# A change to a kernel

A Trainium2 kernel in raw Bass. Each change is traced through the code before it is run; then its result is given, and at the end why.

## The inputs

The reference program's inputs, by name, type and shape:

~~~text
L0_attn_a_x: float32 [1, 2048, 128]
L0_attn_a_W_qkv: float32 [128, 384]
L0_attn_a_q_scale: float32 [128]
L0_attn_a_k_scale: float32 [128]
L0_attn_a_W_out: float32 [128, 128]
L0_attn_b_key_w: float32 [128, 128]
L0_attn_b_key_b: float32 [128]
L0_attn_b_vq_w: float32 [256, 128]
L0_attn_b_out_w: float32 [128, 128]
L0_attn_b_out_b: float32 [128]
L0_ffn_W_r: float32 [128, 128]
L0_ffn_W_k: float32 [128, 128]
L0_ffn_W_v: float32 [128, 128]
L0_ffn_mu_r: float32 [128]
L0_ffn_mu_k: float32 [128]
L1_attn_a_Wq: float32 [128, 128]
L1_attn_a_Wk: float32 [128, 128]
L1_attn_a_Wv: float32 [128, 128]
L1_attn_a_Wo: float32 [128, 128]
L1_attn_a_gn_w: float32 [128]
L1_attn_a_gn_b: float32 [128]
L1_attn_b_Wq: float32 [128, 128]
L1_attn_b_Wk: float32 [128, 128]
L1_attn_b_Wv: float32 [128, 128]
L1_attn_b_Wo: float32 [128, 128]
L1_attn_b_gamma: float32 [128]
L1_attn_b_beta: float32 [128]
L1_attn_b_Wg1: float32 [128, 8]
L1_attn_b_Wg2: float32 [8, 128]
L1_ffn_gate_w: float32 [128, 8]
L1_ffn_w1: float32 [8, 128, 512]
L1_ffn_w2: float32 [8, 512, 128]
L1_ffn_w3: float32 [8, 128, 512]
~~~

## The kernel

This version passes the check below. Parts that the changes do not touch are left out, as marked.

~~~python
import concourse.bass as bass
from concourse import mybir
from contextlib import ExitStack
FP32 = mybir.dt.float32
BF16 = mybir.dt.bfloat16
FP16 = mybir.dt.float16
U32 = mybir.dt.uint32
ACT = mybir.ActivationFunctionType
ALU = mybir.AluOpType
AX = mybir.AxisListType
T = 2048
D = 128
H = 16
HD = D // H
P = 128
NT = T // P
CH = 512
NC = T // CH
TPC = CH // P
E = 8
F = 512
NF = F // P
TOP = 2
ST = TOP * NT + E - 1
PARTS = 3
PRODUCTS = [(0, 0), (1, 0), (2, 0), (0, 1), (1, 1), (0, 2)]
PAIRS = H // 2
MROW = len(PRODUCTS) * HD
KROWS = MROW + PARTS
ONE = 2.0 ** 15
WHOLE = 2.0 ** 11
GH = 4
NG = H // GH
NEG = -1.0e30
MASKED = -1.0e38
C_IDENT = 0
C_PICK = C_IDENT + P
C_HEAD = C_PICK + HD * P
C_RET = C_HEAD + P
# ... lines 40 to 47 stand in the diff
           ("rq", D), ("rk", D), ("rv", D), ("ro", D), ("lq", D), ("lk", D), ("lv", D), ("lo", D), ("lg1", HD),
           ("gate", E)]
VECTORS = ["key_b", "mu_r", "mu_k", "gn_w", "gn_b", "gamma", "beta"]
LOADS = 1 + len(WEIGHTS) + len(VECTORS)
def build(nc, io):
    ctx = ExitStack()
    with ctx:
        def sb(name, shape, dt=FP32):
            return ctx.enter_context(nc.sbuf_tensor(name, shape, dt))
        stage_sems = []
        def sem(name):
            stage_sems.append(nc.alloc_semaphore(name=name))
            return stage_sems[-1]
        def end_stage():
            with nc.Block() as block:
                @block.gpsimd
                def _(pool):
                    nc.clear_and_free_semaphores(stage_sems)
            stage_sems.clear()
        x = sb("x", [P, NT, D])
        xn = sb("xn", [P, NT, D])
# ... lines 69 to 75 stand in the diff
        w["lg2"] = sb("w_lg2", [HD, D])
        vec = sb("vec", [P, len(VECTORS)])
        col = {name: vec[:, i:i + 1] for i, name in enumerate(VECTORS)}
        out_bias = sb("out_bias", [P, D])
        w1 = sb("w1", [P, E, F])
        w3 = sb("w3", [P, E, F])
        w2 = sb("w2", [P, E, NF, D])
        stats = sb("stats", [P, 2 * NT, 6])
        small = sb("small", [P, 10, 2 * NT])
        neghalf = sb("neghalf", [P, NT])
        arena = sb("arena", [P, 24 * 1024 + 8])
        ps = ctx.enter_context(nc.psum_tensor("ps", [P, 8, CH], FP32))
        ident = cst[:, C_IDENT:C_IDENT + P]
        pick = cst[:, C_PICK:C_PICK + HD * P].rearrange("p (e m) -> p e m", e=HD)
        head_mean = cst[:, C_HEAD:C_HEAD + P]
# ... lines 91 to 98 stand in the diff
        moe_loaded = ctx.enter_context(nc.semaphore("moe_loaded"))
        class Chain:
            def __init__(self, eng, s):
                self.eng, self.s, self.n = eng, s, 0
            def __call__(self, ins):
                self.n += 1
                ins.then_inc(self.s, 1)
                self.eng.wait_ge(self.s, self.n)
        class Norm:
            def __init__(self, name, src, dst, n, eps, banks=(0, 1)):
                self.src, self.dst, self.n, self.eps, self.banks = src, dst, n, eps, banks
# ... lines 110 to 115 left out
            def vector(self, dve, after=lambda g: None):
# ... lines 117 to 129 left out
                for g in range(n // 4):
                    dve.wait_ge(self.rstd_ready, g + 1)
                    for t in range(4 * g, 4 * g + 4):
                        ins = nc.vector.tensor_scalar(self.dst[:, t, :], self.src[:, t, :], small[:, 0, t:t + 1],
# ... lines 134 to 141 left out
            def tensor(self, pe, groups=None):
                for g in groups or range(self.n // 4):
# ... lines 144 to 146 left out
                    for i in range(4):
                        ins = nc.tensor.transpose(ps[:, self.banks[g % 2], i * P:(i + 1) * P],
                                                  self.dst[:, 4 * g + i, :], ident)
# ... lines 150 to 155 left out
            for t in tiles:
                ins = nc.vector.bn_stats(stats[:, t, :], src[:, t, :])
            return ins
        def x_statistics(dve, added, c):
            if c >= 0:
                dve.wait_ge(added, c + 1)
# ... lines 162 to 236 stand in the diff
                    if sj == GH:
# ... lines 238 to 250 stand in the diff
            Qs, Ks = (arena[:, i * QK:(i + 1) * QK].bitcast(FP16).rearrange("p (n t) -> p n t", n=PAIRS) for i in (0, 1))
            at = 2 * QK
            parts = arena[:, at:at + 3 * 2 * CH].bitcast(FP16).rearrange("p (b s r t) -> p b s r t", b=2, s=2, r=PARTS)
            at += 3 * 2 * CH
            probs = arena[:, at:at + 2 * GH * CH].rearrange("p (b j q) -> p b j q", b=2, j=GH)
            rest = arena[:, at:at + 2 * 2 * CH].rearrange("p (b s t) -> p b s t", b=2, s=2)
            at += 2 * GH * CH
            osb = arena[:, at:at + 2 * CH].rearrange("p (b q) -> p b q", b=2)
# ... lines 259 to 261 left out
            with ExitStack() as mem:
                def own(name, shape, dt=FP32):
                    return mem.enter_context(nc.sbuf_tensor(name, shape, dt))
                rec = own("rec", [P, 2, TPC, GH])
                mpart = own("mpart", [P, GH, TPC, NC])
                negmax = own("negmax", [P, 2, GH, TPC])
                mwide = own("mwide", [P, GH, P // GH], FP16)
                mparts = mwide[:, :, 0:PARTS * TPC].rearrange("p j (r t) -> p j r t", r=PARTS)
                mrow = own("mrow", [P, P], FP16)
                ident16 = own("ident16", [P, P], FP16)
                srow = own("srow", [P, 2, D])
                scol = own("scol", [P, 2])
                smax = own("smax", [P, 2])
                srec = own("srec", [P, 2])
                spread = own("spread", [P, 2])
# ... lines 277 to 287 stand in the diff
                x_bias = sem("a_x_bias")
                x_normed = sem("a_x_normed")
                x_turned = sem("a_x_turned")
                x_out = sem("a_x_out")
                projected = sem("a_projected")
                qk_out = sem("a_qk_out")
# ... lines 294 to 307 left out
                with nc.Block() as block:
                    @block.sync
                    def _(sp):
                        for c in range(NC):
                            sp.dma_start(x[:, c * TPC:(c + 1) * TPC, :],
                                         io["x"].rearrange("a (t p) d -> p (a t) d", p=P)[:, c * TPC:(c + 1) * TPC, :]).then_inc(x_loaded[c], 16)
# ... lines 314 to 328 stand in the diff
                        sp.dma_start(out_bias[:], io["out_b"].rearrange("(a n) -> a n", a=1).to_broadcast([P, D])).then_inc(loaded, 16)
                        for i, name in enumerate(VECTORS):
                            sp.dma_start(vec[:, i:i + 1], io[name].rearrange("(n a) -> n a", a=1)).then_inc(loaded, 16)
                        def store(c):
                            row = PAIRS * CH
                            for s in (0, 1):
                                r = 0
                                for n in (3, 2, 1):
                                    for side in (0, 1):
                                        half = slice(side * P // 2, (side + 1) * P // 2)
                                        if s == 0:
# ... lines 340 to 355 stand in the diff
                            stack(c)
                        sp.wait_ge(loaded, 16 * LOADS)
                    @block.gpsimd
                    def _(pool):
                        def x_power(c):
                            pool.wait_ge(x_var, c + 1)
# ... lines 362 to 364 left out
                        def qk_power(c):
                            pool.wait_ge(qk_var, c + 1)
                            for s in (0, 1):
                                o = slice(s * TPC, (s + 1) * TPC)
# ... lines 369 to 375 left out
                        for half in vg:
                            nc.gpsimd.memset(half[:, :, :, HD:HD + 1], 1.0)
                            nc.gpsimd.memset(half[:, :, :, HD + 1:P // GH], 0.0)
                    @block.vector
                    def _(dve):
                        link = Chain(dve, link_sem)
                        def variance(st, sm, eps, half, ready):
# ... lines 383 to 388 left out
                            nc.vector.tensor_scalar(mean, mean, half, None, ALU.mult)
                            link(nc.vector.tensor_scalar(m2, m2, 1.0 / D, eps, ALU.mult, ALU.add))
                            nc.vector.scalar_tensor_tensor(out=var, in0=sq, scalar=0.25, in1=m2, op0=ALU.mult,
                                                           op1=ALU.add).then_inc(ready, 1)
# ... lines 393 to 424 left out
                        def scales():
                            dve.wait_ge(scales_loaded, 64)
                            link(nc.vector.scalar_tensor_tensor(out=srow[:], in0=srow[:], scalar=-1.0, in1=srow[:], op0=ALU.mult, op1=ALU.max))
                            link(nc.vector.tensor_reduce(out=smax[:], in_=srow[:], axis=AX.X, op=ALU.max))
# ... lines 429 to 431 left out
                            link(nc.vector.reciprocal(srec[:], smax[:]))
                            nc.vector.scalar_tensor_tensor(out=spread[:], in0=scol[:], scalar=WHOLE, in1=srec[:], op0=ALU.mult,
                                                           op1=ALU.mult).then_inc(scaled, 1)
                        nc.vector.memset(neghalf[:], -0.5)
                        nc.vector.memset(xt[:, 0:1], 0.0)
                        x_variance(0)
# ... lines 438 to 445 stand in the diff
                        qk_variance(0)
                        qk_variance(1)
                        qk_normalise(0)
                        qk_variance(2)
                        qk_normalise(1)
                        dve.wait_ge(scaled, 1)
# ... lines 452 to 463 left out
                    def _(pe):
                        def turn_x(c):
# ... lines 466 to 468 left out
                            for t in range(TPC):
                                ins = nc.tensor.transpose(ps[:, c % 2, t * P:(t + 1) * P], xn[:, c * TPC + t, :], ident)
# ... lines 471 to 481 left out
                        def turn_qk(c):
                            for s in (0, 1):
# ... lines 484 to 486 left out
                                for t in range(TPC):
                                    ins = nc.tensor.transpose(ps[:, 6 + s, t * P:(t + 1) * P], qk[:, c, s, t, :], ident)
# ... lines 489 to 504 left out
                    def _(act):
# ... lines 506 to 514 left out
                        def take_qkv(c):
                            for i in (0, 1):
                                act.wait_ge(projected, 2 * c + i + 1)
                                two = ps[:, 2 + 2 * i:4 + 2 * i, :]
                                t = slice(2 * i, 2 * i + 2)
# ... lines 520 to 556 left out
                STEPS = [(g, c) for c in range(NC) for g in (0, 1)] + [(g, c) for c in reversed(range(NC)) for g in (2, 3)]
                NS = len(STEPS)
                UNIT = [(k, kt, max(0, (kt - c * TPC) * P)) for k, (_, c) in enumerate(STEPS) for kt in range(TPC * (c + 1))]
                u0 = [next(u for u, unit in enumerate(UNIT) if unit[0] == k) for k in range(NS)] + [len(UNIT)]
                MAXIMA = [(k, t, n, kc, CH if kc < c else (t + 1) * P) for k, (_, c) in enumerate(STEPS)
                          for t in range(TPC) for n in (0, 1) for kc in range(c + 1)]
                m0 = [next(m for m, item in enumerate(MAXIMA) if item[0] == k) for k in range(NS)] + [len(MAXIMA)]
                PLAN = attention_order(STEPS, UNIT, u0, MAXIMA, m0)
                RING = {(p[0], p[1]): m for m, p in enumerate(p for p in PLAN if p[0] in ("max", "turn max", "turn values"))}
# ... lines 566 to 576 left out
                ST, O, RB = 3, 3, 4
                with nc.Block() as block:
                    @block.sync
                    def _(sp):
                        for k, (g, c) in enumerate(STEPS):
                            sp.wait_ge(ring_read, RING["turn max", k] + 1)
                            for j in range(GH):
                                row = 64 * (j % 2) + MROW
                                sp.dma_start(Qs[row:row + PARTS, 2 * g + j // 2, c * CH:(c + 1) * CH],
                                             mrow[j * P // GH:j * P // GH + PARTS * TPC, :]).then_inc(max_set, 16)
                            sp.wait_ge(max_set, 16 * GH * (k + 1))
                    @block.gpsimd
                    def _(pool):
                        n = 0
                        def link(ins):
                            nonlocal n
# ... lines 593 to 595 left out
                        for k in range(NS):
                            m, r1 = negmax[:, 0], negmax[:, 1]
                            pool.wait_ge(max_made, k + 1)
                            if k >= 1:
                                pool.wait_ge(ring_ready, RING["turn max", k - 1] + 1)
# ... lines 601 to 606 left out
                    def _(dve):
                        for what, n, *_ in PLAN:
                            if what not in ("max", "turn max", "turn values"):
                                continue
                            m = RING[what, n]
                            bank = RB + 2 * (m % 2)
                            dve.wait_ge(ring_ready, m + 1)
                            if what == "max":
                                k, t, pl, kc, width = MAXIMA[n]
                                nc.vector.tensor_reduce(out=mpart[:, 2 * pl:2 * pl + 2, t, kc], in_=ps[:, bank:bank + 2, 0:width],
                                                        axis=AX.X, op=ALU.max).then_inc(ring_read, 1)
                                if n + 1 == m0[k + 1]:
# ... lines 619 to 621 left out
                                    nc.vector.tensor_reduce(out=negmax[:, 0], in_=mpart[:, :, :, 0:kc + 1],
                                                            axis=AX.X, op=ALU.max, negate=True).then_inc(max_made, 1)
                                    dve.wait_ge(max_made, k + 1)
                            if what == "turn max":
                                if n >= 1:
                                    dve.wait_ge(max_set, 16 * GH * n)
                                nc.vector.tensor_copy(mrow[:], ps[:, bank, 0:P // 2].bitcast(FP16)).then_inc(ring_read, 1)
                            if what == "turn values":
                                g, c = STEPS[n]
                                o = ps[:, bank, :].rearrange("p (t j m) -> p t j m", t=TPC, j=GH)
                                nc.vector.reciprocal(rec[:, n % 2], o[:, :, :, HD]).then_inc(keep_link, 1)
                                dve.wait_ge(keep_link, n + 1)
                                nc.vector.tensor_tensor(
                                    ctxt[:, c * TPC:(c + 1) * TPC, g * GH * HD:(g + 1) * GH * HD].rearrange("p t (j d) -> p t j d", j=GH),
                                    o[:, :, :, 0:HD],
                                    rec[:, n % 2].rearrange("p t (j a) -> p t j a", a=1).to_broadcast([P, TPC, GH, HD]),
                                    ALU.mult).then_inc(ring_read, 1)
                    @block.tensor
                    def _(pe):
                        def free_slot(what, n):
                            m = RING[what, n]
                            if m >= 2:
                                pe.wait_ge(ring_read, m - 1)
# ... lines 645 to 650 stand in the diff
                            if n == m0[k]:
                                pe.wait_ge(stacked[c], 64)
                            bank = free_slot("max", n)
                            for side in (0, 1):
                                ins = nc.tensor.matmul(ps[:, bank + side, 0:width],
                                                       rows(Qs, side, 2 * g + pl, (c * TPC + t) * P, (c * TPC + t + 1) * P),
# ... lines 657 to 663 stand in the diff
                            g, c = STEPS[k]
                            n = GH * u + j
                            if kt == 0 and j == 0:
                                pe.wait_ge(max_set, 16 * GH * (k + 1))
                            if n >= ST:
                                pe.wait_ge(exp_done, n - ST + 1)
                            diagonal = kt >= c * TPC
# ... lines 671 to 677 stand in the diff
                            g, c = STEPS[k]
                            pe.wait_ge(exp_done, GH * (u + 1))
                            if kt == 0 and k >= 1:
                                pe.wait_ge(o_out, k)
                            for j in range(GH):
                                ins = nc.tensor.matmul(ps[32 * j:32 * j + 32, O, off:CH], vg[kt // (NT // 2)][:, kt % (NT // 2), g * GH + j, :],
                                                       probs[:, u % 2, j, off:CH], start=kt == 0, stop=u + 1 == u0[k + 1])
                            ins.then_inc(pv_done, 1)
                        for what, n, *j in PLAN:
                            if what == "max":
                                scores_for_max(n)
                            if what == "scores":
                                scores(n, j[0])
                            if what == "values":
                                values(n)
                            if what == "turn max":
                                pe.wait_ge(max_split, n + 1)
                                bank = free_slot(what, n)
                                nc.tensor.transpose(ps[:, bank, 0:P // 2].bitcast(FP16),
                                                    mwide[:].rearrange("p j m -> p (j m)"), ident16[:]).then_inc(ring_ready, 1)
                            if what == "turn values":
                                pe.wait_ge(o_out, n + 1)
                                bank = free_slot(what, n)
                                for t in range(TPC):
                                    ins = nc.tensor.transpose(ps[:, bank, t * P:(t + 1) * P], osb[:, n % 2, t * P:(t + 1) * P], ident)
                                ins.then_inc(ring_ready, 1)
                    @block.scalar
                    def _(act):
                        for what, n, *j in PLAN:
                            if what == "scores":
                                k, kt, off = UNIT[n]
                                if n >= 2 and j[0] == 0:
                                    act.wait_ge(pv_done, n - 1)
                                act.wait_ge(st_ready, GH * n + j[0] + 1)
                                nc.scalar.activation(probs[:, n % 2, j[0], off:CH], ps[:, (GH * n + j[0]) % ST, off:CH],
                                                     ACT.Exp, scale=exp_scale[:, 0:1]).then_inc(exp_done, 1)
                            if what == "values":
                                k = UNIT[n][0]
                                if n + 1 == u0[k + 1]:
                                    act.wait_ge(pv_done, n + 1)
                                    if k >= 2:
                                        act.wait_ge(ring_ready, RING["turn values", k - 2] + 1)
                                    nc.scalar.copy(osb[:, k % 2, :], ps[:, O, :]).then_inc(o_out, 1)
                project_out("a_out", ctxt, w["wout"], None)
        def project_out(name, src, weight, source_norm):
            turned = sem(name + "_turned")
            copied = sem(name + "_copied")
            product = sem(name + "_product")
            added = sem(name + "_added")
            with nc.Block() as block:
                @block.sync
                def _(sp):
                    sp.dma_start(w1[:], io["w1"].rearrange("e h f -> h e f")).then_inc(moe_loaded, 16)
                    sp.dma_start(w3[:], io["w3"].rearrange("e h f -> h e f")).then_inc(moe_loaded, 16)
                    sp.dma_start(w2[:], io["w2"].rearrange("e (t f) h -> f e t h", f=P)).then_inc(moe_loaded, 16)
                @block.tensor
                def _(pe):
                    def turn(g):
                        if g >= 2:
                            pe.wait_ge(copied, g - 1)
                        for t in range(TPC):
                            ins = nc.tensor.transpose(ps[:, g % 2, t * P:(t + 1) * P], src[:, g * TPC + t, :], ident)
                        ins.then_inc(turned, 1)
                    turn(0)
                    turn(1)
                    for g in range(NC):
# ... lines 744 to 749 left out
                        ins.then_inc(product, 1)
                        if g + 2 < NC:
                            turn(g + 2)
# ... lines 753 to 758 left out
                def _(dve):
                    for g in range(NC):
                        x_statistics(dve, added, g - 1)
                        dve.wait_ge(product, g + 1)
# ... lines 763 to 765 left out
        def channel_mix(name):
            xr = arena[:, 0:T]
            xk = arena[:, T:2 * T]
            diff = arena[:, 2 * T:3 * T]
            rk = arena[:, 3 * T:4 * T]
            ka = arena[:, 4 * T:5 * T]
            r = arena[:, 5 * T:6 * T]
            rv = arena[:, 6 * T:7 * T]
# ... lines 774 to 784 left out
            with nc.Block() as block:
                @block.vector
                def _(dve):
                    norm.vector(dve)
                    for c in range(NC):
                        o = slice(c * CH, (c + 1) * CH)
# ... lines 791 to 795 left out
                    for c in range(NC):
                        o = slice(c * CH, (c + 1) * CH)
# ... lines 798 to 813 left out
                def _(act):
                    norm.scalar(act)
                    for c in range(NC):
                        o = slice(c * CH, (c + 1) * CH)
# ... lines 818 to 849 left out
        def linear_attention(name, kind):
            wq, wk, wv = {"gated": ("hq", "hk", "hv"), "retention": ("rq", "rk", "rv"), "lightning": ("lq", "lk", "lv")}[kind]
            at = [0]
            def take(words):
                at[0] += words
                return arena[:, at[0] - words:at[0]]
# ... lines 856 to 866 left out
            y = take(T)
            gate = take(T)
# ... lines 869 to 873 left out
            v_dram = nc.dram_tensor(name + "_v", [NC, P, CH], FP32, kind="Internal").ap()
# ... lines 875 to 898 left out
            if kind == "gated":
# ... lines 900 to 902 left out
            with nc.Block() as block:
                @block.gpsimd
                def _(pool):
                    norm.gpsimd(pool)
                    wvT = w[wv][:].rearrange("p (h e) -> p h e", e=HD)
                    if kind == "gated":
# ... lines 909 to 926 left out
                def y_statistics(dve, c):
                    dve.wait_ge(sum_out, c + 1)
                    if kind == "lightning":
# ... lines 930 to 933 left out
                def _(dve):
                    norm.vector(dve)
                    def update(n):
# ... lines 937 to 940 left out
                        elif kind == "lightning":
# ... lines 942 to 981 left out
                def _(act):
# ... lines 983 to 1007 left out
                    for n in range(NC * HD):
# ... lines 1009 to 1015 left out
                        if e == 1 and c + 1 < NC:
# ... lines 1017 to 1019 left out
                            nc.scalar.activation(v_full[:, c % 2, :], ps[:, 0, :],
                                                 ACT.Silu if kind == "lightning" else ACT.Copy).then_inc(v_full_out, 1)
# ... lines 1022 to 1093 left out
                def _(sp):
# ... lines 1095 to 1098 left out
                    for c in range(1, NC):
                        sp.wait_ge(v_full_out, c)
                        sp.dma_start(v_dram[c], v_full[:, (c - 1) % 2, :]).then_inc(v_stored, 16)
                        sp.wait_ge(v_stored, 16 * c)
                        for n in (n for n in by_dma if n // HD == c):
                            m = by_dma.index(n)
                            if m >= VB:
                                sp.wait_ge(upd_ready, by_dma[m - VB] + 1)
# ... lines 1107 to 1112 left out
        def retention_out(name, y, z):
# ... lines 1114 to 1125 left out
            product = sem(name + "_gn_product")
            added = sem(name + "_gn_added")
            with nc.Block() as block:
                @block.vector
                def _(dve):
# ... lines 1131 to 1144 left out
                    for c in range(NC):
                        x_statistics(dve, added, c - 1)
                        dve.wait_ge(product, c + 1)
# ... lines 1148 to 1161 left out
                def _(pe):
# ... lines 1163 to 1166 left out
                    for c in range(NC):
# ... lines 1168 to 1173 left out
                        ins.then_inc(product, 1)
        def lightning_out(name, y, gate):
# ... lines 1176 to 1178 left out
            product = sem(name + "_product")
            added = sem(name + "_added")
            with nc.Block() as block:
                @block.vector
                def _(dve):
# ... lines 1184 to 1188 left out
                    for c in range(NC):
                        x_statistics(dve, added, c - 1)
                        dve.wait_ge(product, c + 1)
# ... lines 1192 to 1208 left out
                def _(pe):
                    norm.tensor(pe)
                    for c in range(NC):
# ... lines 1212 to 1217 left out
                        ins.then_inc(product, 1)
        def experts(name, token_rows, result_rows, last):
            at = [0]
# ... lines 1221 to 1269 left out
            with nc.Block() as block:
                @block.vector
                def _(dve):
                    nc.vector.memset(ones, 1.0)
                    nc.vector.memset(ones8, 1.0)
                    nc.vector.tensor_scalar(before, cst[:, C_QMASK:C_QMASK + P], 0.0, None, ALU.is_lt)
                    nc.vector.tensor_scalar(spare_row, count[:, 0:ST], float(P), row_number, ALU.mult, ALU.add)
# ... lines 1277 to 1281 left out
                    link(nc.vector.tensor_scalar(spare_row, spare_row, float(TOP * T + 1), None, ALU.add))
# ... lines 1283 to 1286 left out
                    def first_max(src, m, onehot):
                        link(nc.vector.tensor_reduce(out=m[:, :, 0], in_=src, axis=AX.X, op=ALU.max))
                        link(nc.vector.tensor_tensor(eq, src, wide(m), ALU.is_equal))
                        link(nc.vector.tensor_tensor(eq, eq, per_expert(rank), ALU.mult))
                        link(nc.vector.tensor_reduce(out=mx[:, :, 0], in_=eq, axis=AX.X, op=ALU.max))
                        link(nc.vector.tensor_tensor(onehot, eq, wide(mx), ALU.is_equal))
                    def multiplier(k, src, m, s):
# ... lines 1294 to 1300 left out
                        link(nc.vector.tensor_reduce(out=s[:, :, 0], in_=ex, axis=AX.X, op=ALU.add))
# ... lines 1302 to 1319 left out
                    link(nc.vector.tensor_reduce(out=tiles, in_=over, axis=AX.X, op=ALU.add))
# ... lines 1321 to 1327 left out
                    link(nc.vector.tensor_reduce(out=spot[:, 0, :], in_=t0, axis=AX.X, op=ALU.add))
                    link(nc.vector.tensor_tensor(t0, oh2, place, ALU.mult))
                    link(nc.vector.tensor_reduce(out=spot[:, 1, :], in_=t0, axis=AX.X, op=ALU.add))
# ... lines 1331 to 1339 left out
                    link(nc.vector.tensor_tensor(hit, same_for_all(count[:, 0:ST], KT), per_token(tile_of, KT, ST), ALU.is_equal))
                    nc.vector.tensor_scalar(who[:, :, 1, :], hit, row_up, None, ALU.mult)
                    nc.vector.scalar_tensor_tensor(out=who[:, :, 0, :], in0=per_token(count[:, 0:KT], KT, ST), scalar=float(P), in1=hit,
                                                   op0=ALU.mult, op1=ALU.mult).then_inc(who_ready, 1)
                    PIECES = 4
                    for i in range(PIECES):
                        n = slice(i * KT // PIECES, (i + 1) * KT // PIECES)
                        nc.vector.tensor_tensor(seats[:, n, :], same_for_all(count, KT // PIECES),
                                                per_token(seat_of[:, n], KT // PIECES, P), ALU.is_equal).then_inc(seats_ready, 1)
                    link(nc.vector.tensor_tensor(passed, count[:, 0:ST].rearrange("p (s a) -> p s a", a=1).to_broadcast([P, ST, E]),
                                                 tiles_upto.rearrange("p (a e) -> p a e", a=1).to_broadcast([P, ST, E]), ALU.is_ge))
                    link(nc.vector.tensor_reduce(out=expert_f, in_=passed, axis=AX.X, op=ALU.add))
                    nc.vector.tensor_scalar(expert_of, expert_f, float(E - 1), None, ALU.min).then_inc(expert_known, 1)
                    dve.wait_ge(holders_found, 1)
                    link(nc.vector.tensor_reduce(out=holder, in_=ps[:, 6, 0:2 * ST].rearrange("p (h s) -> p s h", h=2), axis=AX.X, op=ALU.add))
                    link(nc.vector.tensor_scalar(second, holder, T + 0.5, -float(T), ALU.is_gt, ALU.mult))
# ... lines 1356 to 1366 left out
                    for i in range(ST + 2):
                        if i + 1 < ST:
                            take_turned(i + 1)
                        if i < ST:
# ... lines 1371 to 1383 left out
                    for g in range(NC):
                        dve.wait_ge(y_back[g], 16 * TOP)
                        chunk = slice(g * TPC, (g + 1) * TPC)
# ... lines 1387 to 1397 left out
                def _(pool):
# ... lines 1399 to 1402 left out
                    def gather(s):
                        nc.gpsimd.indirect_dma_start(
                            out=xs[:, s, :], out_offset=None, in_=token_rows,
                            in_offset=bass.IndirectOffsetOnAxis(ap=gather_row[:, s:s + 1], axis=0)).then_inc(gathered[s % AHEAD], 16)
# ... lines 1407 to 1411 left out
                    for s in range(ST):
                        pool.wait_ge(y_ready, s + 1)
                        nc.gpsimd.indirect_dma_start(
                            out=result_rows, out_offset=bass.IndirectOffsetOnAxis(ap=result_row[:, s:s + 1], axis=0),
                            in_=y[:, s % YB, :], in_offset=None).then_inc(y_stored[s % YB], 16)
                        if s + AHEAD < ST:
                            gather(s + AHEAD)
                @block.sync
                def _(sp):
                    for g in range(NC):
                        sp.wait_ge(norm.normed, g + 1)
                        sp.dma_start(token_rows[g * CH:(g + 1) * CH, :].rearrange("(t p) d -> p t d", p=P),
                                     xnt[:, g * TPC:(g + 1) * TPC, :]).then_inc(stored_tokens, 16)
                    for b in range(YB):
                        sp.wait_ge(y_stored[b], 16 * len(range(b, ST, YB)))
                    for g in range(NC):
                        for k in range(TOP):
                            r = k * T + g * CH
                            sp.dma_start(back[:, k, g * TPC:(g + 1) * TPC, :],
                                         result_rows[r:r + CH, :].rearrange("(t p) d -> p t d", p=P)).then_inc(y_back[g], 16)
                    if last:
                        for g in range(NC):
                            sp.wait_ge(x_added, 2 * (g + 1))
                            t = slice(g * TPC, (g + 1) * TPC)
                            sp.dma_start(io["out"].rearrange("a (t p) d -> p (a t) d", p=P)[:, t, :], x[:, t, :]).then_inc(x_stored, 16)
                        sp.wait_ge(x_stored, 16 * NC)
                @block.scalar
                def _(act):
                    norm.scalar(act)
                    for i in range(ST + 1):
                        if i < ST:
# ... lines 1443 to 1462 left out
                def _(pe):
# ... lines 1464 to 1470 left out
                    for t in range(TPC):
                        ins = nc.tensor.transpose(ps[:, 3, t * P:(t + 1) * P], logitsT[:, t * P:(t + 1) * P], ident)
# ... lines 1473 to 1478 left out
                    for n in range(KT):
                        if n % (KT // 4) == 0:
                            pe.wait_ge(seats_ready, n // (KT // 4) + 1)
                        ins = nc.tensor.matmul(ps[:, 6, 0:2 * ST], seats[:, n, :], who[:, n].rearrange("p h s -> p (h s)"),
# ... lines 1483 to 1488 left out
                    def turn_x(s):
# ... lines 1490 to 1492 left out
                        nc.tensor.transpose(ps[:, 6, 0:P], xs[:, s, :], ident).then_inc(x_turned, 1)
                    turn_x(0)
                    for i in range(ST + 2):
                        if i < ST:
# ... lines 1497 to 1504 left out
                        if 0 <= s < ST:
# ... lines 1506 to 1508 left out
                            for f in range(NF):
                                ins = nc.tensor.transpose(ps[:, 4 + s % 2, f * P:(f + 1) * P], hid[:, s % 2, f * P:(f + 1) * P], ident)
                            ins.then_inc(hid_turned, 1)
                        if i + 1 < ST:
# ... lines 1513 to 1532 left out
def constants():
    import numpy as np
    c = np.zeros((P, C_F32), np.float32)
    c[:, C_IDENT:C_IDENT + P] = np.eye(P)
    ch = np.arange(P)
    for e in range(HD):
        c[ch, C_PICK + e * P + ch // HD * HD + e] = 1.0
    c[:, C_HEAD:C_HEAD + P] = (ch[:, None] // HD == ch[None, :] // HD) / HD
    h = ch // HD
    c[:, C_RET] = 1.0 - 2.0 ** (-5.0 - h * (8.0 / H))
    start = 2.0 ** (-2.0 ** (-(np.log2(H) - 3)))
    slope = np.array([start * start ** i for i in range(H)], np.float32) * np.float32(1.0 + 1e-05)
# ... lines 1545 to 1554 stand in the diff
    from concourse.bass_utils import run_bass_kernel_spmd
    a = {k: np.asarray(v) for k, v in inputs.items()}
# ... lines 1557 to 1566 stand in the diff
        "rq": a["L1_attn_a_Wq"].T, "rk": a["L1_attn_a_Wk"].T, "rv": a["L1_attn_a_Wv"].T, "ro": a["L1_attn_a_Wo"].T,
        "lq": a["L1_attn_b_Wq"], "lk": a["L1_attn_b_Wk"], "lv": a["L1_attn_b_Wv"], "lo": a["L1_attn_b_Wo"],
        "lg1": a["L1_attn_b_Wg1"], "lg2": a["L1_attn_b_Wg2"], "gate": a["L1_ffn_gate_w"],
        "out_b": a["L0_attn_b_out_b"], "w1": a["L1_ffn_w1"], "w2": a["L1_ffn_w2"], "w3": a["L1_ffn_w3"],
        "q_scale": a["L0_attn_a_q_scale"][turned], "k_scale": a["L0_attn_a_k_scale"][turned], "key_b": a["L0_attn_b_key_b"],
        "mu_r": a["L0_ffn_mu_r"], "mu_k": a["L0_ffn_mu_k"], "gn_w": a["L1_attn_a_gn_w"], "gn_b": a["L1_attn_a_gn_b"],
# ... lines 1573 to 1575 left out
    arrays, io = {}, {}
    for name, v in given.items():
        v = np.ascontiguousarray(v)
        arrays["in_" + name] = v
        io[name] = nc.dram_tensor("in_" + name, v.shape, mybir.dt.from_np(v.dtype), kind="ExternalInput").ap()
    io["out"] = nc.dram_tensor("out_x", (1, T, D), FP32, kind="ExternalOutput").ap()
    build(nc, io)
    r = run_bass_kernel_spmd(nc, [arrays], core_ids=[0])
    return r.results[0]["out_x"]
~~~

## The check

Each version is built for the chip and then run in the instruction-level simulator with its race detector on. The run must end, and the outputs must be finite and agree with the reference within bounds. A version can fail by a data race, a semaphore race, a deadlock, NaN or inf, wrong values, a read of memory that it has not written, or a refusal by the build. The simulator fills memory that was never written with NaN and refuses most reads of bytes that still belong to an earlier tile. The race detector takes semaphore waits and drains, with what follows from them, as order. Queue order serves between TensorE's matmuls and transposes, except in the row-tile case below; on another engine it does not order a compute instruction's write after an earlier compute instruction's read, whatever the distance. It also counts as data races, when nothing orders them, two engines on one PSUM bank and 32-partition quadrant, reads included; two matmuls from different row tiles of one tiling mode into one bank and quadrant; and two Pool instructions in which different Q7 cores both read or both write the same 16 partitions, the cores being counted from each operand's start partition. A wait on an engine's compute instruction covers its earlier compute instructions. Most reads of SBUF or PSUM bytes last written under another tensor's name are refused, padding included.

## Change 1, to the kernel above

~~~diff
--- before.py
+++ after.py
@@ -40,8 +40,7 @@
 C_LT = C_RET + 1
 C_RANK = C_LT + 1
 C_QMASK = C_RANK + E
-C_KMASK = C_QMASK + P
-C_COUNT = C_KMASK + P
+C_COUNT = C_QMASK + P
 C_PART = C_COUNT + P
 C_F32 = C_PART + 1
 WEIGHTS = [("qkv", 3 * D), ("wout", D), ("wr", D), ("wk", D), ("wv", D), ("hk", D), ("hv", D), ("hq", D), ("ho", D),
@@ -69,7 +68,7 @@
         xt = sb("xt", [P, 1 + T])
         xT = xt[:, 1:1 + T]
         cst = sb("cst", [P, C_F32])
-        cstb = sb("cstb", [P, 3 * P], BF16)
+        cstb = sb("cstb", [P, 5 * P], BF16)
         w = {}
         for name, width in WEIGHTS:
             w[name] = sb("w_" + name, [P, width])
@@ -91,8 +90,8 @@
         rank = cst[:, C_RANK:C_RANK + E]
         count = cst[:, C_COUNT:C_PART]
         row_number = cst[:, C_PART:C_PART + 1]
-        identb, qmask, kmask = (cstb[:, i * P:(i + 1) * P] for i in range(3))
-        stacks = [nc.dram_tensor(name, [NC, 2, KROWS, PAIRS * CH], FP16, kind="Internal").ap() for name in ("q_stack", "k_stack")]
+        masks = [(cstb[:, 320 * i:320 * i + P], cstb[:, 320 * i + P:320 * i + 2 * P], cstb[:, 320 * i + 2 * P:320 * (i + 1)]) for i in (0, 1)]
+        stacks = [nc.dram_tensor(name, [NC, 2, MROW, PAIRS * CH], FP16, kind="Internal").ap() for name in ("q_stack", "k_stack")]
         tokens = [nc.dram_tensor(f"tokens{i}", [T, D], FP32, kind="Internal").ap() for i in range(2)]
         results = [nc.dram_tensor(f"results{i}", [(TOP * NT + ST) * P, D], FP32, kind="Internal").ap() for i in range(2)]
         loaded = ctx.enter_context(nc.semaphore("loaded"))
@@ -162,75 +161,76 @@
                 statistics(range(c * TPC, (c + 1) * TPC), x)
         def attention_order(STEPS, UNIT, u0, MAXIMA, m0):
             NS, NU, NM = len(STEPS), len(UNIT), len(MAXIMA)
+            LATENCY, SWITCH, MASK = 0.17, 0.06, 0.12
             plan = []
-            pe, dve, act = 0.0, 0.0, 0.0
+            pe, dve, act, slots = 0.0, 0.0, 0.0, 0
+            row, slot, whole = [0.0, 0.0], [0.0, 0.0], False
             given, su, sj, pv, tm, tv = 0, 0, 0, 0, 0, 0
-            slot = [0.0, 0.0]
-            slots = 0
-            exp_end, pv_end, split_end, set_end, o_end, reduced = [], [], [], [], [], []
-            LATENCY = 0.2
+            exp_end, pv_end, split_end, set_end, o_end = [], [], [], [], []
+            def product(side, columns, diagonal):
+                nonlocal pe
+                start = max(pe, row[side])
+                pe = start + 0.01
+                row[side] = start + columns / 2400 + 0.005 + MASK * diagonal
             while pv < NU or tv < NS:
-                can = []
+                can = {}
                 free = slot[slots % 2]
-                if given < NM:
-                    k = MAXIMA[given][0]
-                    ahead = k - UNIT[min(pv, NU - 1)][0]
-                    if ahead <= 2:
-                        can.append((free, 1, "max"))
+                if given < NM and MAXIMA[given][0] <= tm + 1:
+                    can["max"] = (free, dve - 0.72)
                 if tm < len(split_end):
-                    can.append((max(free, split_end[tm]), 0, "turn max"))
+                    can["turn max"] = (max(free, split_end[tm]), -1e9)
                 if tv < len(o_end):
-                    can.append((max(free, o_end[tv]), 0, "turn values"))
-                if su < NU and UNIT[su][0] < len(set_end):
+                    can["turn values"] = (max(free, o_end[tv]), pe + 1.0)
+                if su < NU and UNIT[su][0] < len(set_end) and su - pv < 2:
                     n = GH * su + sj
-                    at = set_end[UNIT[su][0]]
-                    if n >= 3:
-                        at = max(at, exp_end[n - 3] + 0.05)
-                    if su - pv < 2:
-                        can.append((at, 3, "scores"))
-                if pv < NU and len(exp_end) >= GH * (pv + 1):
+                    can["scores"] = (max(set_end[UNIT[su][0]], exp_end[n - 3] + 0.06 if n >= 3 else 0.0), act - 1.37)
+                if pv < NU and len(exp_end) >= GH * (pv + 1) and tv >= UNIT[pv][0] - 1:
                     k = UNIT[pv][0]
-                    at = exp_end[GH * pv + GH - 1] + 0.1
+                    at = exp_end[GH * pv + GH - 1] + 0.06
                     if pv == u0[k] and k >= 1:
                         at = max(at, o_end[k - 1])
-                    can.append((at, 2, "values"))
-                ready = [c for c in can if c[0] <= pe]
-                at, _, what = min(ready, key=lambda c: c[1]) if ready else min(can)
-                pe = max(pe, at)
+                    can["values"] = (at, act + 0.6 * (GH * (pv + 2) - len(exp_end)) - 1.7)
+                ready = [w for w in can if can[w][0] <= pe]
+                what = min(ready, key=lambda w: can[w][1]) if ready else min(can, key=lambda w: can[w])
+                pe = max(pe, can[what][0])
+                if what in ("max", "scores") and whole:
+                    pe += SWITCH
+                    row, whole = [pe, pe], False
+                if what in ("turn max", "turn values", "values") and not whole:
+                    pe, whole = max(pe, *row) + SWITCH, True
                 if what == "max":
-                    k, t, pl, kc, width = MAXIMA[given]
-                    diagonal = kc == STEPS[k][1]
-                    pe += width / 2400 + 0.04 + 0.2 * diagonal
-                    dve = max(dve, pe + LATENCY) + 2 * width / 960 + 0.06
-                    slot[slots % 2] = dve
-                    slots += 1
+                    k, t, n, kc, width = MAXIMA[given]
+                    for side in (0, 1):
+                        product(side, width, kc == STEPS[k][1])
+                    dve = max(dve, max(row) + LATENCY) + 0.166 + 0.0019 * width
+                    slot[slots % 2] = dve + 0.06
                     plan.append((what, given))
                     given += 1
                     if given == m0[k + 1]:
-                        dve += 0.2
-                        split_end.append(dve + 1.5)
+                        dve += 0.25
+                        split_end.append(dve + 1.7)
                 if what == "turn max":
-                    pe += 0.1
+                    pe += 0.12
                     dve = max(dve, pe + LATENCY) + 0.2
-                    slot[slots % 2] = dve
-                    slots += 1
-                    set_end.append(dve + 3.0)
+                    slot[slots % 2] = dve + 0.06
+                    set_end.append(dve + 2.6)
                     plan.append((what, tm))
                     tm += 1
                 if what == "turn values":
                     pe += 1.0
                     dve = max(dve, pe + LATENCY) + 0.6
-                    slot[slots % 2] = dve
-                    slots += 1
+                    slot[slots % 2] = dve + 0.06
                     plan.append((what, tv))
                     tv += 1
+                if what in ("max", "turn max", "turn values"):
+                    slots += 1
                 if what == "scores":
                     k, kt, off = UNIT[su]
-                    pe += (CH - off) / 2400 * 0.8 + 0.02 + 0.1 * (kt >= STEPS[k][1] * TPC)
-                    start = max(act, pe + LATENCY)
+                    product(sj % 2, CH - off, kt >= STEPS[k][1] * TPC)
+                    start = max(act, row[sj % 2] + LATENCY)
                     if sj == 0 and su >= 2:
                         start = max(start, pv_end[su - 2])
-                    act = start + (CH - off) / 960 + 0.03
+                    act = start + 0.227 + 0.00075 * (CH - off)
                     exp_end.append(act)
                     plan.append((what, su, sj))
                     sj += 1
@@ -238,13 +238,13 @@
                         su, sj = su + 1, 0
                 if what == "values":
                     k, _, off = UNIT[pv]
-                    pe += (CH - off) / 500 + 0.1
-                    pv_end.append(pe + 0.1)
+                    pe += (CH - off) / 500 + 0.02
+                    pv_end.append(pe + 0.2)
                     plan.append((what, pv))
                     pv += 1
                     if pv == u0[k + 1]:
-                        act = max(act, pe + LATENCY) + 0.6
-                        o_end.append(act)
+                        act = max(act, pe + LATENCY) + 0.5
+                        o_end.append(act + 0.06)
             return plan
         def softmax_attention():
             QK = PAIRS * T // 2
@@ -277,11 +277,13 @@
                 exp_scale = own("exp_scale", [P, 1])
                 qsmall = own("qsmall", [P, 7, NC, 2 * TPC])
                 xstats = own("xstats", [P, NT, 6])
+                masks32 = own("masks32", [P, 5 * P])
                 x_loaded = [sem(f"x_loaded{c}") for c in range(NC)]
+                masks_loaded = sem("a_masks_loaded")
                 qkv_loaded = sem("a_qkv_loaded")
                 tables_loaded = sem("a_tables_loaded")
                 scales_loaded = sem("a_scales_loaded")
-                extra_stored = sem("a_extra_stored")
+                extra_loaded = sem("a_extra_loaded")
                 link_sem = sem("a_link")
                 x_var = sem("a_x_var")
                 x_rstd = sem("a_x_rstd")
@@ -314,15 +316,14 @@
                             if c == 0:
                                 sp.dma_start(cst[:], io["cst"]).then_inc(tables_loaded, 16)
                                 sp.dma_start(w["qkv"][:], io["qkv"]).then_inc(qkv_loaded, 16)
+                        sp.dma_start(masks32[:], io["masks"]).then_inc(masks_loaded, 16)
                         for i, name in enumerate(("q_scale", "k_scale")):
                             sp.dma_start(srow[:, i, :], io[name].rearrange("(a n) -> a n", a=1).to_broadcast([P, D])).then_inc(scales_loaded, 16)
                             sp.dma_start(scol[:, i:i + 1], io[name].rearrange("(n a) -> n a", a=1)).then_inc(scales_loaded, 16)
-                        for i in (0, 1):
-                            sp.dma_start(
-                                bass.AP(tensor=stacks[i].tensor, offset=MROW * PAIRS * CH,
-                                        ap=[[KROWS * PAIRS * CH, 2 * NC], [1, PARTS * PAIRS * CH]]),
-                                bass.AP(tensor=io["extra"].tensor, offset=i * PARTS * PAIRS * CH,
-                                        ap=[[0, 2 * NC], [1, PARTS * PAIRS * CH]])).then_inc(extra_stored, 16)
+                        for i, stack_of in enumerate((Qs, Ks)):
+                            for side in (0, 1):
+                                row = 64 * side + MROW
+                                sp.dma_start(stack_of[row:row + PARTS].rearrange("r n t -> r (n t)"), io["extra"][i]).then_inc(extra_loaded, 16)
                         for name, _ in WEIGHTS[1:]:
                             sp.dma_start(w[name][:], io[name]).then_inc(loaded, 16)
                         sp.dma_start(w["lg2"][:], io["lg2"]).then_inc(loaded, 16)
@@ -340,16 +341,16 @@
                                             src = parts[half, c % 2, s, 0:n, :]
                                         else:
                                             src = parts[half, c % 2, s, 3 - n:4 - n, :].to_broadcast([P // 2, n, CH])
-                                        sp.dma_start(bass.AP(tensor=stacks[s].tensor, offset=((c * 2 + side) * KROWS + r * HD) * row,
+                                        sp.dma_start(bass.AP(tensor=stacks[s].tensor, offset=((c * 2 + side) * MROW + r * HD) * row,
                                                              ap=[[CH, P // 2], [HD * row, n], [1, CH]]), src).then_inc(stored[c], 16)
                                     r += n
                         def stack(c):
                             sp.wait_ge(stored[c], 16 * 12)
                             for side in (0, 1):
                                 for dst, src in ((Qs, stacks[0]), (Ks, stacks[1])):
-                                    sp.dma_start(dst[64 * side:64 * side + KROWS, :, c * CH:(c + 1) * CH],
+                                    sp.dma_start(dst[64 * side:64 * side + MROW, :, c * CH:(c + 1) * CH],
                                                  src[c, side].rearrange("r (n t) -> r n t", n=PAIRS)).then_inc(stacked[c], 16)
-                        sp.wait_ge(extra_stored, 32)
+                        sp.wait_ge(extra_loaded, 64)
                         for c in range(NC):
                             sp.wait_ge(low, 2 * (c + 1))
                             store(c)
@@ -438,8 +439,8 @@
                         x_variance(1)
                         dve.wait_ge(tables_loaded, 16)
                         nc.vector.tensor_copy(ident16[:], ident)
-                        nc.vector.tensor_copy(identb, ident)
-                        nc.vector.tensor_copy(cstb[:, P:3 * P], cst[:, C_QMASK:C_QMASK + 2 * P])
+                        dve.wait_ge(masks_loaded, 16)
+                        nc.vector.tensor_copy(cstb[:], masks32[:])
                         x_variance(2)
                         x_variance(3)
                         scales()
@@ -645,6 +646,11 @@
                             return RB + 2 * (m % 2)
                         def rows(stack, side, pair, a, z):
                             return stack[64 * side:64 * side + KROWS, pair, a:z]
+                        def add_mask(which, side, out):
+                            half = slice(64 * side, 64 * side + 64)
+                            left, right, table = masks[which]
+                            nc.tensor.matmul(out[:, 0:64], left[half], table[half], start=False, stop=False)
+                            return nc.tensor.matmul(out[:, 64:P], right[half], table[half], start=False, stop=True)
                         def scores_for_max(n):
                             k, t, pl, kc, width = MAXIMA[n]
                             g, c = STEPS[k]
@@ -657,7 +663,7 @@
                                                        rows(Ks, side, 2 * g + pl, kc * CH, kc * CH + width), start=True, stop=kc < c)
                             if kc == c:
                                 for side in (0, 1):
-                                    ins = nc.tensor.matmul(ps[:, bank + side, width - P:width], identb, qmask, start=False, stop=True)
+                                    ins = add_mask(0, side, ps[:, bank + side, width - P:width])
                             ins.then_inc(ring_ready, 1)
                         def scores(u, j):
                             k, kt, off = UNIT[u]
@@ -671,7 +677,7 @@
                             ins = nc.tensor.matmul(ps[:, n % ST, off:CH], rows(Ks, j % 2, 2 * g + j // 2, kt * P, (kt + 1) * P),
                                                    rows(Qs, j % 2, 2 * g + j // 2, c * CH + off, (c + 1) * CH), start=True, stop=not diagonal)
                             if diagonal:
-                                ins = nc.tensor.matmul(ps[:, n % ST, off:off + P], identb, kmask, start=False, stop=True)
+                                ins = add_mask(1, j % 2, ps[:, n % ST, off:off + P])
                             ins.then_inc(st_ready, 1)
                         def values(u):
                             k, kt, off = UNIT[u]
@@ -1545,10 +1551,24 @@
     c[:, C_LT] = np.exp(-slope.astype(np.float64))[h]
     c[:, C_RANK:C_RANK + E] = E - np.arange(E)
     c[:, C_QMASK:C_QMASK + P] = np.where(ch[None, :] > ch[:, None], MASKED, 0.0)
-    c[:, C_KMASK:C_KMASK + P] = np.where(ch[:, None] > ch[None, :], MASKED, 0.0)
     c[:, C_COUNT:C_PART] = np.arange(C_PART - C_COUNT)
     c[:, C_PART] = ch
     return c
+def mask_tables():
+    import numpy as np
+    n = np.arange(64)
+    m = np.zeros((2, 64, 320), np.float32)
+    m[0, n[:63], n[:63]] = 1.0
+    m[0, n[:63], P + 64 + n[:63]] = 1.0
+    m[0, 63, P:P + 64] = 1.0
+    m[0, :, 2 * P:] = np.where(n[None, :] > n[:, None], MASKED, 0.0)
+    m[0, 63, 2 * P:] = MASKED
+    m[1, n[1:], n[1:]] = 1.0
+    m[1, 0, 64:P] = 1.0
+    m[1, n[1:], P + 64 + n[1:]] = 1.0
+    m[1, :, 2 * P:] = np.where(n[:, None] > n[None, :], MASKED, 0.0)
+    m[1, 0, 2 * P:] = MASKED
+    return np.tile(np.concatenate([m[0], m[1]], axis=1), (2, 1))
 def kernel(**inputs):
     import numpy as np
     import concourse.bacc as bacc
@@ -1557,10 +1577,10 @@
     vq = a["L0_attn_b_vq_w"]
     turned = np.array([(2 * pair + side) * HD + d for side in range(2) for d in range(HD) for pair in range(PAIRS)])
     order = np.concatenate([turned, D + turned, np.arange(2 * D, 3 * D)])
-    extra = np.zeros((2, PARTS * PAIRS * CH), np.float16)
+    extra = np.zeros((2, PARTS, PAIRS * T), np.float16)
     extra[1] = ONE
     given = {
-        "x": a["L0_attn_a_x"], "cst": constants(), "extra": extra,
+        "x": a["L0_attn_a_x"], "cst": constants(), "extra": extra, "masks": mask_tables(),
         "qkv": a["L0_attn_a_W_qkv"][:, order], "wout": a["L0_attn_a_W_out"],
         "wr": a["L0_ffn_W_r"].T, "wk": a["L0_ffn_W_k"].T, "wv": a["L0_ffn_W_v"].T,
         "hk": a["L0_attn_b_key_w"].T, "hv": vq[:D].T, "hq": vq[D:].T, "ho": a["L0_attn_b_out_w"].T,
~~~

### Trace

1. The diff, in order.
- Constants: `C_KMASK` goes, so `C_COUNT`, `C_PART` and `C_F32` drop by 128.
- `cstb` grows from 3P to 5P, cut into `masks` triples. The DRAM `stacks` lose the PARTS rows.
- `attention_order`: new timing model, priorities and gates. This alters PLAN, which PE, DVE and ACT all follow.
- New SBUF `masks32`, new semaphore `a_masks_loaded`, and `extra_stored` becomes `extra_loaded`.
- SP: a DMA of `masks`, and four DMAs of `extra` straight into rows of `Qs`/`Ks`. `store` and `stack` use MROW.
- DVE: a wait and one copy into `cstb`.
- PE: `add_mask` replaces the K=128 identity matmul by two K=64 matmuls.
- Host: `mask_tables`, and `extra` reshaped.

2. Constants. C_RET=1280, C_LT=1281, C_RANK=1282, C_QMASK=1290, C_COUNT=1418, C_PART=1546, C_F32=1547. `count` is still 128 wide, and `experts` still reads C_QMASK, which is still filled. No printed line still names C_KMASK, `identb`, `qmask` or `kmask`.

3. Space. `cst` shrinks 512 bytes, `cstb` grows 512 and `masks32` adds 2560. Printed top-level tensors come to about 192,500 bytes per partition, of which `arena` is 98,336 and w1/w2/w3 are 49,152. The stage's own tensors are about 6,200. The total is near 198,700 against about 208 KiB usable by the Trainium skill's SBUF page, so it fits with about 14 KB over.

4. Mask layout. `masks[i]` takes columns 320i to 320i+127 (left), +128 to +255 (right), +256 to +319 (table), ending at 640 = 5P. `mask_tables` gives [64, 640] tiled twice to [128, 640] float32. Both partition halves hold the same bytes.

5. Is the max mask right? There the output has queries on partitions and keys in columns, and keys above the query must be masked.
- Left block: query m<63 picks table row m, masked where col>m. Query 63 picks nothing, and needs nothing in keys 0..63. Queries 64..127 have zero columns.
- Right block: queries 0..63 pick row 63, all MASKED. Query 64+n, n<63, picks row n. Query 127 picks none.
- All four quadrants are right.

6. Is the score mask right? Keys are on partitions and queries in columns; key > query is masked.
- Left: keys 1..63 pick row n, masked where n>col. Key 0 picks none. Keys 64..127 pick row 0, all MASKED.
- Right: keys 65..127 pick row n; key 64 and keys 0..63 pick none, as needed.
- Products are 1 or 0 times about -1e38, finite in bf16 and fp32. Each output sees at most one nonzero mask term, so no overflow.

7. `add_mask` on TensorE. Operands: lhsT [64,128], rhs [64,64], both starting at partition 0 or 64, output [128,64] in PSUM. The score matmul has K=51 at the same start, hence the same row tile. Does another row tile hit the same bank? In `scores_for_max`, side 0 uses `bank` and side 1 uses `bank + 1`. In `scores` only side j%2 touches bank n%3. Reuse, for example n=0 (side 0) then n=3 (side 1), is held by `pe.wait_ge(exp_done, n - ST + 1)`, which is 1 for n=3: exp 0 has read the bank, and it had waited for `st_ready`. No row-tile conflict.

8. Accumulation. The score matmul starts with `start=True` over its whole width and sets the written bits; both mask matmuls use `start=False` on columns inside it, so they add. Columns 0:64 never get `stop=True` directly. The Trainium skill's PSUM page says last_mm has no observable effect on hardware, so on a chip the sum stands.

9. Completion. The increment sits on the last mask matmul, side 1. The TensorE page says matmuls start and end in program order, so side 0's bank is done too.

10. Mask load. SP increments `masks_loaded` by 16; DVE waits 16, then copies `masks32` to `cstb`. SP issues that DMA with no wait in front in the printed lines. PE reads `cstb` only in the next Block. The semaphore has one DMA and one waiter.

11. Extra rows. Destinations are partitions 48..50 and 112..114 of `Qs` and `Ks`, 16384 fp16 each, matching `extra[i]` of [3, 16384]. The count is 4×16=64 and SP waits for 64. Q rows are zero, K rows ONE. Could `stack` overwrite them? It now covers rows 64·side to 64·side+47, so the rows are disjoint. `Qs`/`Ks` hold arena words 0..16383, while `parts`, `probs` and `osb` start from 16384. This is the stage that loads `x`, so no earlier arena user appears. Lines 259 to 261 are left out and may hold other views; the printed offsets put none over words 0..16383.

12. Extra rows against readers. `max_set` DMAs overwrite Q rows 48..50 and 112..114 for one step's pairs and chunk, in the next Block, after SP's wait. `scores_for_max` for that step finished before `turn max` was read. Every (g,c) step is distinct, so a later step's max products read rows still zero. DRAM offsets `(c*2+side)*MROW + r*HD` match the new stack shape, and `stacked[c]` still totals 64.

13. Does the planner ever find `can` empty? Max is allowed for k ≤ tm+1, and turn max whenever a split is due; turn values follow each finished step. Values of step k need tv ≥ k-1, whose `o_end` entries 0..k-2 already exist. Something is always available until the end. `n-3`, `su-2` and `o_end[k-1]` indices exist when used. `product` sees the rebound `row` by closure, and `pe` is nonlocal.

14. Does the new order deadlock?
- Max of step k is emitted only after turn max k-2. Pool for step k-1 waits on exactly turn max k-2, so `negmax` can be released. Lines 619 to 621 are left out; a wait there for step k-1's split would be met.
- ACT's exp for unit u waits `pv_done` u-1; `su - pv < 2` puts values u-2 earlier.
- ACT's copy for step k waits turn values k-2; the tv gate puts that before any values of step k. PE's `o_out` k wait needs only the copy for k-1.
- For k=0 and 1, tv ≥ -1 and ≥ 0 hold at once, and ACT has no wait there. For the last step, k=7, tv ≥ 6 means turn values 5 is out.
- `free_slot` waits for ring_read m-1, an earlier ring entry that DVE serves in order.
No cycle is found.

15. Does dropping the old `ahead <= 2` limit expose a buffer? `mrow` is held by DVE's wait `max_set` 64n, `mwide` by Pool's `ring_ready` wait, `mpart` by DVE's own `max_made` wait. None relied on distance from `pv`.

16. Forecast: no fault found. The riskiest new accesses are the half-array mask matmuls accumulating next to the other side's products; the separate banks per side and the `exp_done` wait close them. Next is the direct write of `extra`, closed by `sp.wait_ge(extra_loaded, 64)`. The version should pass; the remaining doubt lies in the left-out lines.

Verdict before the run: it passes the check (chance of passing: 86 in 100).

### Result

The version passed the check.

## Why change 1 passed

A near version deadlocked:

~~~text
DeadlockException: Deadlock detected!
simulate(): machine quiescent with 13 timeline(s) still parked — deadlock:
  Core 0: ACT waits for PE, PE waits for ACT.
  Core 0: ACT is stuck at I-7052 (TensorCopy, kernel.py:726): a_ring_ready (Sem138) is 286 and must be >= 343. PE I-4846 (Matmult, kernel.py:653) would add 1, but comes 12 instructions after I-4831, where PE is stuck; 65 more instructions would add to it.
  Core 0: PE is stuck at I-4831 (Matmult, kernel.py:677): a_exp_done (Sem145) is 451 and must be >= 452. ACT I-7054 (Activation, kernel.py:718) would add 1, but comes 1 instruction after I-7052, where ACT is stuck; 188 more instructions would add to it.
[cut]
~~~

From that version to this one:

~~~diff
--- before.py
+++ after.py
@@ -185,5 +185,5 @@
                     n = GH * su + sj
                     can["scores"] = (max(set_end[UNIT[su][0]], exp_end[n - 3] + 0.06 if n >= 3 else 0.0), act - 1.37)
-                if pv < NU and len(exp_end) >= GH * (pv + 1):
+                if pv < NU and len(exp_end) >= GH * (pv + 1) and tv >= UNIT[pv][0] - 1:
                     k = UNIT[pv][0]
                     at = exp_end[GH * pv + GH - 1] + 0.06
~~~

The likeliest place to break was the order of PLAN, which PE, ACT and DVE all follow. On a step's last unit ACT runs `act.wait_ge(ring_ready, RING["turn values", k - 2] + 1)` before its copy into `osb`. PE must therefore reach that turn without needing any exponential that ACT runs after the copy.

The near version lacked only `tv >= UNIT[pv][0] - 1`. Its message shows ACT at the copy, with `a_ring_ready` at 286 of 343, and PE at a score matmul, with `a_exp_done` at 451 of 452. From `n - ST + 1` = 452, n is 454: unit 113, j = 2. By the `STEPS` and `UNIT` lists unit 113 is the second of step 10, so the blocked copy is step 9's and likely waits for turn values 7. Exponential 451, which PE needed, stood behind that copy in ACT's queue. The turn stood behind the score matmul in PE's queue.

With the gate, values of step k enter PLAN only after turn values 0 to k-2. PE issues that turn before step k's last values, so ACT's wait needs nothing later. The deciding rule comes from the code's waits and queue orders; the message shows the cycle. The earlier kernel had no such gate: it gave a ready "turn values" priority 0 against 2 for "values", a preference rather than a guarantee.

On a chip. No chip run of this version is shown, and a pass in the simulator leaves that open.

The trace in hindsight. Step 14 decided it: "the tv gate puts that before any values of step k" is exactly what the near version lacked. One detail there is false: "For the last step, k=7". NC is 4, so `STEPS` has 8 + 8 = 16 entries and the last k is 15; the gate then demands tv ≥ 14, so turn values 13 is already in PLAN. The conclusion survives.

Step 16 ranks the mask matmuls and the `extra` load as riskiest and leaves out the gate, the one line shown to matter. Steps 11 and 14 lean on left-out lines 259 to 261 and 619 to 621; the pass settles those doubts for the simulator. Step 13's "Something is always available until the end" was argued only in outline, and the build's completion settles it.

To carry over. When a change reorders a plan that several engines share, check for each cross-engine wait that the plan puts the awaited item ahead of anything on the producing engine that needs work queued behind the waiter; here the gate on `tv` ensures it for ACT's wait on "turn values".
